# A change to a kernel

A Trainium2 kernel in raw Bass. Each change is traced through the code before it is run; then its result is given, and at the end why.

## The inputs

From the reference program:

~~~python
kernel_name = 'mk_gnn_resnorm_d2_gnn_r32_3bb84b'
~~~

The reference program's inputs, by name, type and shape:

~~~text
x: float32 [256, 768]
src: int32 [4096]
dst: int32 [4096]
L0_gnn_W1: float32 [768, 6144]
L0_gnn_a_src1: float32 [8, 768]
L0_gnn_a_dst1: float32 [8, 768]
L0_gnn_b1: float32 [6144]
L0_gnn_W2: float32 [6144, 768]
L0_gnn_a_src2: float32 [1, 768]
L0_gnn_a_dst2: float32 [1, 768]
L0_gnn_b2: float32 [768]
L1_gnn_W1: float32 [768, 1024]
L1_gnn_a_src1: float32 [4, 256]
L1_gnn_a_dst1: float32 [4, 256]
L1_gnn_b1: float32 [1024]
L1_gnn_g1: float32 [1024]
L1_gnn_be1: float32 [1024]
L1_gnn_Wr1: float32 [768, 1024]
L1_gnn_br1: float32 [1024]
L1_gnn_W2: float32 [1024, 768]
L1_gnn_a_src2: float32 [1, 768]
L1_gnn_a_dst2: float32 [1, 768]
L1_gnn_b2: float32 [768]
L1_gnn_g2: float32 [768]
L1_gnn_be2: float32 [768]
L1_gnn_Wr2: float32 [1024, 768]
L1_gnn_br2: float32 [768]
~~~

## The kernel

This version passes the check below. Parts that the changes do not touch are left out, as marked.

~~~python
from contextlib import ExitStack
import concourse.bass as bass
from concourse import mybir
ALU = mybir.AluOpType
ACT = mybir.ActivationFunctionType
F32 = mybir.dt.float32
F32R = mybir.dt.float32r
BF16 = mybir.dt.bfloat16
I32 = mybir.dt.int32
P = 128
N = 256
NT = N // P
D = 768
KD = D // P
H0 = 8
H1, C1 = 4, 256
HC = H1 * C1
KH = HC // P
E = 4096
ET = E // P
BANK = 512
SLOPE = 0.2
EPS = 1e-5
FAR = -1.0e30
CH = KD
RG = 3
POOL_CH = CH
DVE_CH = CH - POOL_CH
FIRST = 1
PHASES = 2 * H0
A_CONV2, A_GAT1A, A_GAT1B, A_GAT2 = H0, H0 + 1, H0 + 2, H0 + 3
HH = H1 // 2
HW = HH * C1
def block1_plan():
    plan = []
    pool, dve = POOL_CH * PHASES - FIRST, DVE_CH * PHASES + FIRST
    loads = [PHASES] * RG
    free_at = [("pool", pool - 4), ("pool", pool - 2), ("pool", pool)]
    used0 = CH * PHASES
    def group(what, part, k, width, who, slots, used):
        nonlocal pool, dve
        g = group.n % RG
        group.n += 1
        loads[g] += 1
# ... lines 45 to 55 left out
    group.n = 0
    slots_w = CH * D // HW
    wide = 4 * KD
    for i in range(0, wide, 3):
        slots, needs = [], []
        for j in range(i, i + 3):
            slots.append(j % slots_w)
            if j < slots_w:
                needs.append(used0 - CH + (HW * (j + 1) - 1) // D + 1)
            else:
                needs.append(used0 + j - slots_w + 1)
        half, k = divmod(i, KD)
        group("W1" if half < 2 else "Wr1", half % 2, k, HW, "dve" if i in (6, 9) else "pool", slots, needs)
    for i in range(0, 2 * KH, 2):
        slots, needs = [], []
        for j in (i, i + 1):
            slot = (j + 4) % CH
            slots.append(slot)
            if j < CH:
                lo, hi = D * slot // HW, (D * (slot + 1) - 1) // HW
                needs.append(used0 + max(max(m for m in range(wide) if m % slots_w == v)
# ... lines 77 to 81 left out
def build_gnn(nc, x, src, dst, b0_W1, b0_as1, b0_ad1, b0_b1, b0_W2, b0_as2, b0_ad2, b0_b2,
# ... lines 83 to 87 left out
    with ctx:
        def sb(name, shape, dt=F32):
            return ctx.enter_context(nc.sbuf_tensor(name, shape, dt))
        def sem(name):
            return ctx.enter_context(nc.semaphore(name))
# ... lines 93 to 124 left out
        PAIRS = NT * H1
# ... lines 126 to 149 left out
        def hot(t, which):
            at = ((t % per_home) * 2 + which) * N
            return hot_homes[t // per_home][:, at:at + N]
# ... lines 153 to 155 left out
        def ramp(t):
            return hot(t, 0) if t < ET else self_home[:, (t - ET) * N:(t - ET + 1) * N]
        iota_i = hs[:, 0:N].bitcast(I32)
        ramp_sum = hs[:, N:(1 + NT) * N]
        ps = ctx.enter_context(nc.psum_tensor("ps", [P, 8 * BANK], F32))
        PROJ, ACC = 0, 3 * BANK
        S_AT, T_AT = 6 * BANK, 7 * BANK
        NAT_AT = [0, 6 * BANK]
        X1T_AT = [3 * BANK, 5 * BANK]
        X1T_PARTS = [4, KD]
        H1_PART = KH // 2
        ELU_AT = [2 * BANK, 6 * BANK, 7 * BANK]
        AM_AT = [T_AT, S_AT + N]
        TOP_AT = T_AT + N
        XT_AT = 0
        B1_AT = 6 * BANK
        COUNT_AT = [6 * BANK, 6 * BANK + N]
        iota_ps = ps[:, T_AT:T_AT + N]
        ACT_RAMPS = 20
        COUNT_HALF = 16
        raw_full = [sem(f"raw_full{g}") for g in range(RG)]
        hi_done = sem("hi_done")
        lo_by = {"pool": sem("lo_pool"), "dve": sem("lo_dve")}
        chunk_used = sem("chunk_used")
        first_loaded = sem("first_loaded")
        x_loaded = sem("x_loaded")
        b2_loaded = sem("b2_loaded")
        edges_loaded = sem("edges_loaded")
        b1_loaded = sem("b1_loaded")
        rows_loaded = sem("rows_loaded")
        att_loaded = sem("att_loaded")
        half_set = sem("half_set")
        zeros_set = sem("zeros_set")
        consts = sem("consts")
# ... lines 190 to 197 left out
        ident_cast = sem("ident_cast")
        ramp_biased = sem("ramp_biased")
        hot_done = sem("hot_done")
        ramp_act_done = sem("ramp_act_done")
# ... lines 202 to 205 left out
        edge_counts_done = sem("edge_counts_done")
        counts_done = sem("counts_done")
        far_done = sem("far_done")
        b1_ps = sem("b1_ps")
# ... lines 210 to 220 left out
        a_dst_done = sem("a_dst_done")
        scores_bc = sem("scores_bc")
        masked = sem("masked")
        top_done = sem("top_done")
# ... lines 225 to 274 left out
        FIRST_PHASE = 0
        def slot_hi(c):
            return ring_hi[:, c * D:(c + 1) * D]
        def slot_lo(c):
            return ring_lo[:, c * D:(c + 1) * D]
        def raw_chunk(c):
            return raw[:, c // 2, (c % 2) * D:(c % 2 + 1) * D]
        def split_hi(eng, p, c, reused=True):
            if p is FIRST_PHASE and c == 0:
                eng.wait_ge(first_loaded, 16)
            elif c % 2 == 0 or p is FIRST_PHASE and c == 1:
                eng.wait_ge(raw_full[c // 2], 16 * p + 16)
            if reused:
                eng.wait_ge(chunk_used, CH * p + c - CH + 1)
            eng.activation(slot_hi(c), raw_chunk(c), ACT.Copy).then_inc(hi_done, 1)
        def lo_count(p, c):
            if c < POOL_CH and not (p is FIRST_PHASE and c < FIRST):
                return lo_by["pool"], POOL_CH * p + c + 1 - FIRST
            if c < FIRST:
                return lo_by["dve"], c + 1
            return lo_by["dve"], DVE_CH * p + c - POOL_CH + 1 + FIRST
        def split_lo(eng, p, c):
            eng.wait_ge(hi_done, CH * p + c + 1)
            eng.tensor_tensor(slot_lo(c), raw_chunk(c), slot_hi(c).bitcast(F32), ALU.subtract)\
               .then_inc(lo_count(p, c)[0], 1)
        def split_hi1(eng, q):
            if q["first"]:
                eng.wait_ge(raw_full[q["raw_group"]], q["full"])
            eng.wait_ge(chunk_used, q["used"])
            w = q["width"]
            eng.activation(ring_hi[:, q["ring_at"]:q["ring_at"] + w],
                           raw[:, q["raw_group"], q["raw_at"]:q["raw_at"] + w], ACT.Copy)\
               .then_inc(hi_done, 1)
        def split_lo1(eng, q):
            eng.wait_ge(hi_done, q["n"] + 1)
            w = q["width"]
            eng.tensor_tensor(ring_lo[:, q["ring_at"]:q["ring_at"] + w],
                              raw[:, q["raw_group"], q["raw_at"]:q["raw_at"] + w],
                              ring_hi[:, q["ring_at"]:q["ring_at"] + w].bitcast(F32), ALU.subtract)\
               .then_inc(lo_by[q["who"]], 1)
        def is_gat1(a):
            return isinstance(a, int) and a in (A_GAT1A, A_GAT1B)
        def heads_of(a):
            return HH if is_gat1(a) else 1
        def first_head(a):
            return HH * (a - A_GAT1A) if is_gat1(a) else 0
        def feat(t, a, i):
            if is_gat1(a):
                at = i * HC + (a - A_GAT1A) * HW
                return t[:, at:at + HW]
            return t[:, i * D:(i + 1) * D]
        def summed(a, i):
            if isinstance(a, int) and a == A_GAT2:
                return z[:, i * D:(i + 1) * D]
            return feat(hs, a, i)
        def source_at(a, i):
            if is_gat1(a):
                at = i * HC + (a - A_GAT1A) * HW
                return ps[:, at:at + HW]
            at = (ACC if isinstance(a, int) and a in (0, A_CONV2) else PROJ) + i * D
            return ps[:, at:at + D]
        def pT_at(a, k):
            return (2 - 2 * k + a - A_GAT1A) * BANK if is_gat1(a) else T_AT
        def s_at(a, k):
            return (a - A_GAT1A) * BANK + k * N if is_gat1(a) else S_AT
        def elu_at(h, q):
            if isinstance(h, int) and h == 0 and q == 0:
                return ACC
            return ELU_AT[q]
        def heads_before(a):
            return a if not isinstance(a, int) or a <= A_GAT1A else a + min(a - A_GAT1A, 2) * (HH - 1)
        def before(a):
            return 2 * heads_before(a)
        def in_block0(a):
            return not isinstance(a, int) or a < H0
        def projected(h):
            return CH if isinstance(h, int) and h == 0 else 2 * CH * h
        def late(a):
            return a - H0
        def before_late(a):
            return before(a) - 2 * H0
        def am_at(i):
            return ps[:, AM_AT[i]:AM_AT[i] + N]
        def x1T_part(t, i, part):
            k0, k1 = 0 if part == 0 else X1T_PARTS[0], X1T_PARTS[part]
            at = X1T_AT[i] + k0 * P
            return (t[:, k0:k1, i * P:(i + 1) * P],
                    ps[:, at:at + (k1 - k0) * P].rearrange("p (k n) -> p k n", n=P))
        def shift(i):
            at = NT * N + i * D
            return am[:].rearrange("p a b c -> p (a b c)")[:, at:at + D]
        def h1T_at(half_at, i):
            return (4 + 2 * i + half_at) * BANK
        def h1T_part(t, half_at, i):
            at = h1T_at(half_at, i)
            return (t[:, half_at * H1_PART:(half_at + 1) * H1_PART, i * P:(i + 1) * P],
                    ps[:, at:at + H1_PART * P].rearrange("p (k n) -> p k n", n=P))
        OUT_HALVES = (slice(0, D // 2), slice(D // 2, D))
        ON_ACT = [(0, 0), (2, 1), (3, 0)]
        def scaled_late(a):
            return isinstance(a, int) and a >= A_CONV2
        WT_AT = [T_AT, 2 * BANK]
        def tiles_before(a):
            return NT if a == A_GAT2 else 0
        def weights_tile(t, i):
            return (t[:, 0, :, i * P:(i + 1) * P],
                    ps[:, WT_AT[i]:WT_AT[i] + N].rearrange("p (j n) -> p j n", n=P))
        def pT_before(a):
            return heads_before(a) - (1 if isinstance(a, int) and a > A_CONV2 else 0)
        PASSES = 3
        def three(hi_a, lo_a, hi_b, lo_b):
            return ((hi_a, hi_b), (hi_a, lo_b), (lo_a, hi_b))
        @block.sync
        def _(sp):
            w1 = b0_W1.rearrange("(k p) (h c) -> p k h c", p=P, c=D)
            w2 = b0_W2.rearrange("(h k p) c -> p h k c", p=P, k=KD)
            def load(p, g, view):
                dst_ap = raw[:, g, :].rearrange("p (k c) -> p k c", k=2)
                sp.dma_start(dst_ap, view).then_inc(raw_full[g], 16)
            def load_phase(p, view):
                for g in range(RG):
                    sp.wait_ge(lo_by["pool"], POOL_CH * p - POOL_CH + 2 * (g + 1) - FIRST)
                    load(p, g, view(g))
            def w1_of(h):
                return lambda g: w1[:, 2 * g:2 * g + 2, bass.ds(h, 1), :].rearrange("p k h c -> p k (h c)")
            def w2_of(h):
                return lambda g: w2[:, bass.ds(h, 1), 2 * g:2 * g + 2, :].rearrange("p h k c -> p (h k) c")
# ... lines 402 to 404 left out
            for g in range(1, RG):
                load(0, g, w1_of(0)(g))
            sp.wait_ge(lo_by["dve"], FIRST)
            load_phase(1, w1_of(1))
            load_phase(2, w2_of(0))
# ... lines 410 to 448 left out
            def features_lo(a, tiles=range(NT)):
                for i in tiles:
                    pool.wait_ge(h_hi_done, 2 * a + i + 1)
                    pool.tensor_tensor(feat(h_lo, a, i), summed(a, i), feat(h_hi, a, i).bitcast(F32),
                                       ALU.subtract).then_inc(h_lo_done, 1)
            def phase_lo(p):
                for c in range(POOL_CH):
                    split_lo(pool, p, c)
            def head(h):
                phase_lo(2 * h)
                phase_lo(2 * h + 1)
# ... lines 460 to 525 left out
        def _(act):
            def load_att(n, a_src, a_dst, width, reused=True):
                if reused:
                    act.wait_ge(a_dst_done, 2 * n)
                for half_at, v in ((0, a_src), (1, a_dst)):
                    act.dma_start(att[:, half_at * width:(half_at + 1) * width], v.partition_broadcast(P))\
                       .then_inc(att_loaded, 16)
            def att_row(t, h):
                return t[bass.ds(h, 1), :]
            act.wait_ge(half_set, 1)
            act.activation(rstd[:, 0:1], half[:, :], ACT.Exp)
            act.dma_start(edges[:, 0, :], src.rearrange("(p t) -> p t", p=P)).then_inc(edges_loaded, 16)
            act.dma_start(edges[:, 1, :], dst.rearrange("(p t) -> p t", p=P)).then_inc(edges_loaded, 16)
            act.dma_start(b1_rows[:, :], b0_b1.rearrange("(t p) -> t p", p=P)).then_inc(b1_loaded, 16)
            def ramps(first, end):
                for t in range(first, end):
                    bias = edges_f[:, 0, t:t + 1] if t < ET else self_f[:, t - ET:t - ET + 1]
                    act.activation(ramp(t), iota[:, :], ACT.Relu, bias=bias).then_inc(ramp_act_done, 1)
            for b in range(3):
                act.wait_ge(xT_ps, b + 1)
                act.activation(xT_hi[:, 2 * b:2 * b + 2, :].rearrange("p k n -> p (k n)"),
                               ps[:, XT_AT + b * BANK:XT_AT + (b + 1) * BANK], ACT.Copy).then_inc(xT_hi_done, 1)
                if b == 0:
                    split_hi(act, FIRST_PHASE, 0, reused=False)
            load_att(0, b0_as1[0:1, :], b0_ad1[0:1, :], D, reused=False)
            split_hi(act, FIRST_PHASE, 1, reused=False)
            act.wait_ge(iota_cast, 2)
            act.wait_ge(self_cast, 1)
            ramps(ET, ET + NT)
            act.wait_ge(ramp_biased, 1)
            ramps(0, 6)
            split_hi(act, FIRST_PHASE, 2, reused=False)
            split_hi(act, FIRST_PHASE, 3, reused=False)
            ramps(6, 10)
            split_hi(act, FIRST_PHASE, 4, reused=False)
            split_hi(act, FIRST_PHASE, 5, reused=False)
            act.dma_start(rows_d[:, 3, :], b0_b2.partition_broadcast(P)).then_inc(b2_loaded, 16)
            ramps(10, 16)
            def features_copy(a, chunks, tile0=None, tiles=range(NT)):
                for i in tiles:
                    if i == 0 and tile0 is not None:
                        act.wait_ge(tile0_done, tile0)
                    elif i == 0 or tile0 is not None:
                        act.wait_ge(chunk_used, chunks)
                    act.activation(feat(hs, a, i), source_at(a, i), ACT.Copy).then_inc(hs_done, 1)
            def projected_hi(h):
                act.wait_ge(a_dst_done, 2 * h + 2)
                for i in range(NT):
                    act.activation(feat(h_hi, h, i), source_at(h, i), ACT.Copy).then_inc(h_hi_done, 1)
            def features_hi(a, tiles=range(NT)):
                for i in tiles:
                    if isinstance(a, int) and a == A_GAT2:
                        act.wait_ge(b2_added, i + 1)
                    else:
                        act.wait_ge(hs_done, 2 * late(a) + i + 1)
                    act.activation(feat(h_hi, a, i), summed(a, i), ACT.Copy).then_inc(h_hi_done, 1)
            def layer_norm(n, i, to, t):
                act.wait_ge(offset_done, ON_ACT.index((n, i)) + 1)
                act.activation(to, t, ACT.Identity, bias=offset[:, i:i + 1], scale=rstd[:, i:i + 1])\
                   .then_inc(act_normed, 1)
            y = [z[:, i * D:(i + 1) * D] for i in range(NT)]
            def exps(a):
                act.wait_ge(bias_done, 2 * a + 2)
                for k in range(first_head(a), first_head(a) + heads_of(a)):
                    for i in range(NT):
                        c = 2 * k + i
                        act.activation(e1[:, k, i, :], am[:, k, i, :], ACT.Exp, bias=bias1[:, c:c + 1])\
                           .then_inc(exps_done, 1)
                        act.activation(e2[:, k, i, :], am[:, k, i, :], ACT.Exp, bias=bias2[:, c:c + 1],
                                       scale=SLOPE).then_inc(exps_done, 1)
            def exps0(h):
                act.wait_ge(bias_done, 2 * h + 2)
                for i in (1, 0):
                    act.activation(e1[:, 0, i, :], am_at(i), ACT.Exp, bias=bias1[:, i:i + 1]).then_inc(e_done, 1)
                    act.activation(am_at(i), am_at(i), ACT.Exp, bias=bias2[:, i:i + 1], scale=SLOPE)\
                       .then_inc(e_done, 1)
            def weights_hi(a):
                for k in range(heads_of(a)):
                    act.wait_ge(pT_ps, pT_before(a) + k + 1)
                    at = pT_at(a, k)
                    act.activation(pT_hi[:, first_head(a) + k, :, :].rearrange("p j n -> p (j n)"),
                                   ps[:, at:at + 2 * N], ACT.Copy).then_inc(pT_hi_done, 1)
            def weights_tiles_hi(a):
                for i in range(NT):
                    act.wait_ge(wt_ps, tiles_before(a) + i + 1)
                    act.activation(*weights_tile(pT_hi, i), ACT.Copy).then_inc(wt_hi_done, 1)
            def elu(h):
                for q in range(3):
                    act.wait_ge(agg_done, 3 * h + q + 1)
                    for c in range(2):
                        t = 2 * q + c
                        at = elu_at(h, q) + c * N
                        act.activation(z[:, t * N:(t + 1) * N], ps[:, at:at + N], ACT.Relu,
                                       bias=b1_minus[:, bass.ds(KD * h + t, 1)], scale=-1.0).then_inc(elu_relu, 1)
                    if q >= 1:
                        elu_hi(h, q - 1)
                    act.wait_ge(elu_relu, 6 * h + 2 * q + 2)
                    pair = z[:, 2 * q * N:(2 * q + 2) * N]
                    act.activation(pair, pair, ACT.Exp, scale=-1.0).then_inc(elu_exp, 1)
                elu_hi(h, 2)
            def elu_hi(h, q):
                act.wait_ge(z_done, 6 * h + 2 * q + 2)
                at = elu_at(h, q)
                act.activation(zT_hi[:, 2 * q:2 * q + 2, :].rearrange("p k n -> p (k n)"),
                               ps[:, at:at + 2 * N], ACT.Copy, bias=-1.0).then_inc(z_hi_done, 1)
            def att_for(h, last=False):
                if last:
                    load_att(h, b0_as2[0:1, :], b0_ad2[0:1, :], D)
                else:
                    load_att(h, att_row(b0_as1, h), att_row(b0_ad1, h), D)
            def softmax_and_elu(h, last=False):
                projected_hi(h)
                exps0(h)
                att_for(h + 1, last)
                for c in range(4):
                    split_hi(act, 2 * h + 1, c)
                weights_hi(h)
                for c in (4, 5):
                    split_hi(act, 2 * h + 1, c)
                elu(h)
            def head(h, last=False):
                for c in range(CH):
                    split_hi(act, 2 * h, c)
                softmax_and_elu(h, last)
            for c in (0, 1):
                split_hi(act, 1, c)
            ramps(16, ACT_RAMPS)
            for c in range(2, CH):
                split_hi(act, 1, c)
            projected_hi(0)
            att_for(1)
            act.wait_ge(counted, NT)
            act.activation(ramp_sum, ps[:, COUNT_AT[0]:COUNT_AT[0] + NT * N], ACT.Copy).then_inc(ramps_copied, 1)
            for c in (0, 1, 2):
                split_hi(act, 2, c)
            exps0(0)
            split_hi(act, 2, 3)
            weights_hi(0)
            act.wait_ge(b1_ready, 2)
            elu(0)
            split_hi(act, 2, 4)
            split_hi(act, 2, 5)
            softmax_and_elu(1)
            with act.Fori(2, H0 - 1) as h:
                head(h)
# ... lines 671 to 673 left out
            def chunks_hi(first, end):
                for q in plan[first:end]:
                    split_hi1(act, q)
            for i in range(NT):
                features_copy(A_CONV2, CH * PHASES, tile0=1, tiles=(i,))
                features_hi(A_CONV2, tiles=(i,))
            chunks_hi(0, 3)
# ... lines 681 to 711 left out
            def h1_hi(half_at, i):
                act.wait_ge(h1T_ps, NT * half_at + i + 1)
                act.activation(*h1T_part(zT_hi, half_at, i), ACT.Copy).then_inc(h1T_hi_done, 1)
# ... lines 715 to 733 left out
        def _(pe):
            def pieces(i):
                return ((0, BANK, 0), (BANK, D, BANK)) if i == 0 else ((0, N, D), (N, D, 2 * BANK))
            def product(at, i, lhs_hi, lhs_lo, w_hi, w_lo, start, stop, bank2_wait=None, piece=None):
                last = None
                for n, (a, b) in enumerate(three(lhs_hi, lhs_lo, w_hi, w_lo)):
                    for lo, hi, to in pieces(i) if piece is None else pieces(i)[piece:piece + 1]:
                        if to == 2 * BANK and n == 0 and bank2_wait is not None:
                            pe.wait_ge(*bank2_wait)
                        last = pe.matmul(ps[:, at + to:at + to + hi - lo], a, b[:, lo:hi],
                                         start=start and n == 0 and to != D,
                                         stop=stop and n == PASSES - 1, skip_group_check=True)
                return last
            def chunk(p, c):
                pe.wait_ge(*lo_count(p, c))
            def node_tile(t, k, i):
                return t[:, k, i * P:(i + 1) * P]
            def keep_warm(times, at):
                for _ in range(times):
                    pe.matmul(ps[:, at:at + BANK], zeros[:, 0:P], zeros[:, :], start=True, stop=True)
            def project_chunk(p, h, c, loop=False, at=PROJ):
                chunk(p, c)
                for i in range(NT):
                    by_piece = c == 0 and i == 1 and loop
                    for piece in (0, 1) if by_piece else (None,):
                        wait = (z_lo_done, 3 * h - 2) if by_piece else None
                        last = product(at, i, node_tile(xT_hi, c, i), node_tile(xT_lo, c, i),
                                       slot_hi(c), slot_lo(c), c == 0, c == CH - 1, wait, piece=piece)
                last.then_inc(chunk_used, 1)
            def accumulate(p, h, c):
                if c % 2 == 0:
                    pe.wait_ge(z_lo_done, 3 * h + c // 2 + 1)
                chunk(p, c)
                for i in range(NT):
                    last = product(ACC, i, node_tile(zT_hi, c, i), node_tile(zT_lo, c, i),
                                   slot_hi(c), slot_lo(c), False, False)
                last.then_inc(chunk_used, 1)
            def scores(a):
                pe.wait_ge(a_src_done, before(a) + 2 * heads_of(a))
                for k in range(heads_of(a)):
                    for j in range(NT):
                        c, at = 2 * (first_head(a) + k) + j, s_at(a, k) + j * P
                        last = pe.transpose(ps[:, at:at + P], a_s[:, c:c + 1].to_broadcast([P, P]), ident[:, :])
                last.then_inc(scores_bc, 1)
            def weights(a):
                for k in range(heads_of(a)):
                    if scaled_late(a):
                        pe.wait_ge(p_done, before(a) + 2 * (k + 1))
                    else:
                        pe.wait_ge(norm_done, before(a) + 2 * (k + 1))
                    t = e2 if scaled_late(a) else am
                    for j in range(NT):
                        for i in range(NT):
                            at = pT_at(a, k) + j * N + i * P
                            last = pe.transpose(ps[:, at:at + P], t[:, first_head(a) + k, i, j * P:(j + 1) * P],
                                                ident[:, :])
                    last.then_inc(pT_ps, 1)
            def weights_tiles(a):
                for i in range(NT):
                    pe.wait_ge(p_done, before(a) + i + 1)
                    for j in range(NT):
                        last = pe.transpose(ps[:, WT_AT[i] + j * P:WT_AT[i] + (j + 1) * P],
                                            e2[:, 0, i, j * P:(j + 1) * P], ident[:, :])
                    last.then_inc(wt_ps, 1)
            def aggregate_T(h):
                pe.wait_ge(h_lo0_done, 2 * h + 2)
                pe.wait_ge(pT_lo_done, h + 1)
                for q in range(3):
                    for c in range(2):
                        ch = (2 * q + c) * P
                        at = elu_at(h, q) + c * N
                        for j in range(NT):
                            f = [feat(t, 0, j)[:, ch:ch + P] for t in (h_hi, h_lo)]
                            for n, (a, b) in enumerate(three(*f, pT_hi[:, 0, j, :], pT_lo[:, 0, j, :])):
                                last = pe.matmul(ps[:, at:at + N], a, b,
                                                 start=c == 0 and j == 0 and n == 0,
                                                 stop=j == NT - 1 and n == PASSES - 1, skip_group_check=True)
                    last.then_inc(agg_done, 1)
            def aggregate(a):
                pe.wait_ge(h_lo_done, 2 * late(a) + 2)
                for i in range(NT):
                    pe.wait_ge(wt_lo_done, tiles_before(a) + i + 1)
                    for j in range(NT):
                        w = [t[:, 0, j, i * P:(i + 1) * P] for t in (pT_hi, pT_lo)]
                        for n, (l, r) in enumerate(three(*w, feat(h_hi, a, j), feat(h_lo, a, j))):
                            for lo, hi in ((0, BANK), (BANK, D)):
                                last = pe.matmul(ps[:, NAT_AT[i] + lo:NAT_AT[i] + hi], l, r[:, lo:hi],
                                                 start=j == 0 and n == 0, stop=j == NT - 1 and n == PASSES - 1)
                    last.then_inc(nat_done, 1)
# ... lines 823 to 832 left out
            pe.wait_ge(b1_loaded, 16)
            pe.transpose(ps[:, B1_AT:B1_AT + H0 * KD], b1_rows[:, :], ident[0:H0 * KD, 0:H0 * KD])\
              .then_inc(b1_ps, 1)
            for c in range(CH):
                if c % 2 == 0:
                    pe.wait_ge(xT_lo_done, c // 2 + 1)
                project_chunk(FIRST_PHASE, 0, c, at=ACC)
            def count_edges(first, end):
                for t in range(first, end):
                    pe.wait_ge(hot_done, t + 1)
                    if t < ACT_RAMPS:
                        pe.wait_ge(ramp_act_done, NT + t + 1)
                    else:
                        pe.wait_ge(ramp_dve_done, t - ACT_RAMPS + 1)
                    for i in range(NT):
                        last = pe.matmul(ps[:, COUNT_AT[i]:COUNT_AT[i] + N], hot(t, 1)[:, i * P:(i + 1) * P],
                                         ramp(t), start=t == 0 and i == 0, stop=t == ET - 1, skip_group_check=True)
                        if t == ET - 1:
                            last.then_inc(counted, 1)
            def count_loops():
                pe.wait_ge(ident_cast, 1)
                pe.wait_ge(ramp_act_done, NT)
                for i in range(NT):
                    pe.matmul(ps[:, COUNT_AT[i]:COUNT_AT[i] + N], ident_b, ramp(ET + i),
                              start=False, stop=False, skip_group_check=True)
            for c in range(CH):
                if c == 2:
                    pe.wait_ge(b1_ready, 2)
                    count_edges(0, COUNT_HALF)
                if c == 3:
                    count_loops()
                    count_edges(COUNT_HALF, ET)
                if c == 4:
                    pe.wait_ge(counts_done, 1)
                    scores(0)
                project_chunk(1, 1, c)
            weights(0)
            def clear_acc(b):
                pe.matmul(ps[:, ACC + b * BANK:ACC + (b + 1) * BANK], zeros[:, 0:P], zeros[:, :],
                          start=True, stop=False, skip_group_check=True)
            pe.wait_ge(h_lo0_done, NT)
            clear_acc(1)
            clear_acc(2)
            aggregate_T(0)
            pe.wait_ge(z_lo_done, 1)
            clear_acc(0)
            def rest_of_head(h):
                for c in range(CH):
                    if c == 1:
                        pe.wait_ge(z_lo_done, 3 * h)
                        scores(h)
                    if c == 5:
                        weights(h)
                    accumulate(2 * h, h - 1, c)
                aggregate_T(h)
            rest_of_head(1)
            with pe.Fori(2, H0) as h:
                for c in range(CH):
                    project_chunk(2 * h - 1, h, c, loop=True)
                rest_of_head(h)
            def last_accumulate(c, i, piece=None):
                return product(ACC, i, node_tile(zT_hi, c, i), node_tile(zT_lo, c, i), slot_hi(c), slot_lo(c),
                               False, c == CH - 1, piece=piece)
            for c in range(CH):
                if c % 2 == 0:
                    pe.wait_ge(z_lo_done, 3 * (H0 - 1) + c // 2 + 1)
                chunk(PHASES - 1, c)
                last = last_accumulate(c, 0)
            last.then_inc(tile0_done, 1)
            for c in range(CH):
                last_accumulate(c, 1, piece=1)
            pe.wait_ge(hs_done, 2 * late(A_CONV2) + 1)
            for c in range(CH):
                last_accumulate(c, 1, piece=0).then_inc(chunk_used, 1)
            pe.wait_ge(z_lo_done, 3 * H0)
# ... lines 908 to 916 left out
            def transpose_x1(i):
                if i == 0:
                    pe.wait_ge(act_normed, 1)
                else:
                    pe.wait_ge(x1_done, 1)
                for k in range(KD):
                    at = X1T_AT[i] + k * P
                    last = pe.transpose(ps[:, at:at + P], x_sb[:, i, k * P:(k + 1) * P], ident[:, :])
                    if k + 1 in X1T_PARTS:
                        last.then_inc(x1T_ps, 1)
# ... lines 927 to 941 left out
            def narrow_product(q, at, i, **more):
                pe.wait_ge(lo_by[q["who"]], q["lo"])
                k, w = q["k"], q["ring_at"]
                return product(at, i, node_tile(zT_hi, k, i), node_tile(zT_lo, k, i),
                               ring_hi[:, w:w + D], ring_lo[:, w:w + D], k == 0, k == KH - 1, **more)
# ... lines 947 to 977 left out
            def transpose_h1(half_at, i):
                pe.wait_ge(h1_done, NT * half_at + i + 1)
                for k in range(H1_PART):
                    at = h1T_at(half_at, i) + k * P
                    ch = i * HC + (half_at * H1_PART + k) * P
                    last = pe.transpose(ps[:, at:at + P], z[:, ch:ch + P], ident[:, :])
                last.then_inc(h1T_ps, 1)
# ... lines 985 to 1017 left out
            for q in wr2[:H1_PART]:
                if q["k"] == 1:
                    scores(A_GAT2)
                for i in range(NT):
                    if q["k"] == H1_PART - 1 and i == 1:
                        weights_tiles(A_GAT2)
                    last = narrow_product(q, 3 * BANK, i)
                last.then_inc(chunk_used, 1)
            aggregate(A_GAT2)
            for q in wr2[H1_PART:]:
                last = narrow_product(q, 3 * BANK, 0)
            last.then_inc(tile0_done, 1)
            for q in wr2[H1_PART:]:
                last = narrow_product(q, 3 * BANK, 1, piece=1)
            last.then_inc(own_bank_done, 1)
            pe.wait_ge(r2_added, 1)
            for q in wr2[H1_PART:]:
                narrow_product(q, 3 * BANK, 1, piece=0).then_inc(chunk_used, 1)
        @block.vector
        def _(dve):
            def input_lo(b):
                dve.wait_ge(xT_hi_done, b + 1)
                dve.tensor_tensor(xT_lo[:, 2 * b:2 * b + 2, :].rearrange("p k n -> p (k n)"),
                                  ps[:, XT_AT + b * BANK:XT_AT + (b + 1) * BANK],
                                  xT_hi[:, 2 * b:2 * b + 2, :].rearrange("p k n -> p (k n)").bitcast(F32),
                                  ALU.subtract).then_inc(xT_lo_done, 1)
            dve.wait_ge(iota_ready, 1)
            dve.tensor_copy(iota_ps, iota_i).then_inc(iota_cast, 1)
            dve.tensor_copy(iota[:, :], iota_i).then_inc(iota_cast, 1)
            dve.wait_ge(self_ready, 1)
            dve.tensor_copy(self_f[:, :], self_i[:, :]).then_inc(self_cast, 1)
            dve.wait_ge(consts, 2)
            dve.tensor_copy(ident_b, ident[:, :]).then_inc(ident_cast, 1)
            dve.wait_ge(edges_loaded, 32)
            dve.tensor_copy(edges_f[:, :, :], edges[:, :, :]).then_inc(edges_cast, 1)
            dve.wait_ge(edges_cast, 1)
            dve.tensor_scalar(edges_f[:, 0, :], edges_f[:, 0, :], -1.0, 1.0, ALU.mult, ALU.add)\
               .then_inc(ramp_biased, 1)
            input_lo(0)
            split_lo(dve, FIRST_PHASE, 0)
            input_lo(1)
            input_lo(2)
            dve.wait_ge(b1_ps, 1)
            dve.tensor_scalar(b1_plus[:, :], ps[:, B1_AT:B1_AT + H0 * KD], 1.0, None, ALU.add).then_inc(b1_ready, 1)
            dve.tensor_scalar(b1_minus[:, :], ps[:, B1_AT:B1_AT + H0 * KD], -1.0, None, ALU.mult)\
               .then_inc(b1_ready, 1)
            dve.wait_ge(iota_cast, 1)
            dve.wait_ge(ramp_biased, 1)
            for t in range(ET):
                dve.tensor_scalar(hot(t, 1), iota_ps, edges_f[:, 1, t:t + 1], None, ALU.is_equal)\
                   .then_inc(hot_done, 1)
                if t >= ACT_RAMPS:
                    dve.tensor_scalar(ramp(t), iota_ps, edges_f[:, 0, t:t + 1], 0.0, ALU.add, ALU.max)\
                       .then_inc(ramp_dve_done, 1)
            def dots(a, t, half_at, done, tiles=range(NT)):
                n = heads_of(a)
                w, row = (C1, HC) if n > 1 else (D, D)
                junk = (e1, e2)[half_at][:].rearrange("p a b c -> p (a b c)")
                for i in tiles:
                    if half_at == 0 and in_block0(a):
                        dve.wait_ge(chunk_used, projected(a))
                    elif half_at == 0:
                        dve.wait_ge(hs_done, 2 * late(a) + i + 1)
                    of = source_at(a, i) if in_block0(a) else feat(hs, a, i)
                    for k in range(first_head(a), first_head(a) + n):
                        at = (k * NT + i) * w if n > 1 else i * D
                        dve.tensor_tensor_reduce(junk[:, at:at + w],
                                                 of[:, (k - first_head(a)) * w:(k - first_head(a) + 1) * w],
                                                 att[:, half_at * row + k * w:half_at * row + (k + 1) * w],
                                                 1.0 - SLOPE if in_block0(a) and half_at else 1.0, 0.0,
                                                 ALU.mult, ALU.add, t[:, 2 * k + i:2 * k + i + 1])\
                           .then_inc(done, 1)
            def add_b2(i):
                dve.tensor_tensor(summed(A_GAT2, i), feat(hs, A_GAT2, i), rows_d[:, 0, :], ALU.add)\
                   .then_inc(b2_added, 1)
            def both_dots(a, between=()):
                pairs = a + 1 if not isinstance(a, int) or a < A_GAT1B else a
                dve.wait_ge(att_loaded, 32 * pairs)
                if isinstance(a, int) and a in (A_CONV2, A_GAT1A, A_GAT2):
                    for i in range(NT):
                        if a == A_GAT2 and i == 0:
                            dve.wait_ge(hs_done, 2 * late(a) + 1)
                            add_b2(0)
                        dots(a, a_s, 0, a_src_done, tiles=(i,))
                        dots(a, a_d, 1, a_dst_done, tiles=(i,))
                        for q in between if i == 0 else ():
                            split_lo1(dve, q)
                else:
                    dots(a, a_s, 0, a_src_done)
                    dots(a, a_d, 1, a_dst_done)
            def maxima(a):
# ... lines 1109 to 1111 left out
                dve.wait_ge(a_dst_done, upto)
                dve.wait_ge(scores_bc, a + 1)
                dve.tensor_scalar(a_d2[:, small], a_d[:, small], SLOPE, None, ALU.mult)
                for k in range(heads_of(a)):
# ... lines 1116 to 1129 left out
                def greater(g, k, i):
                    dve.wait_ge(exps_done, 2 * before_late(a) + 4 * k + 2 * (i + 1))
                    dve.tensor_tensor(e1[:, g, i, :], e1[:, g, i, :], e2[:, g, i, :], ALU.max)\
                       .then_inc(emax_done, 1)
# ... lines 1134 to 1136 left out
                    for i in () if by_tile else range(NT):
                        greater(g, k, i)
                    for i in range(NT):
                        c = 2 * g + i
                        if by_tile:
                            greater(g, k, i)
                        dve.wait_ge(emax_done, before_late(a) + 2 * k + i + 1)
                        dve.scalar_tensor_tensor(e2[:, g, i, :], e1[:, g, i, :], 1.0, counts[:, i, :], ALU.mult,
                                                 ALU.mult, accum_out=zsum[:, c:c + 1]).then_inc(p_done, 1)
            def dots0(h):
                dve.wait_ge(att_loaded, 32 * (h + 1))
                dots(h, a_s, 0, a_src_done)
                dots(h, a_d, 1, a_dst_done, tiles=(0,))
                dve.wait_ge(scores_bc, h + 1)
                dots(h, a_d, 1, a_dst_done, tiles=(1,))
            def masked_maxima(h):
                for i in range(NT):
                    dve.tensor_tensor_reduce(am_at(i), ps[:, S_AT:S_AT + N], far[:, i, :], 1.0, -3.0e38,
                                             ALU.add, ALU.max, ps[:, TOP_AT + i:TOP_AT + i + 1]).then_inc(masked, 1)
                dve.wait_ge(masked, 2 * h + 2)
                dve.wait_ge(a_dst_done, 2 * h + 2)
                top = ps[:, TOP_AT:TOP_AT + NT]
                d = a_d[:, 0:NT]
                dve.scalar_tensor_tensor(cap1[:, :], top, -SLOPE, d, ALU.mult, ALU.add).then_inc(cap_done, 1)
                dve.scalar_tensor_tensor(cap2[:, :], top, -1.0, d, ALU.mult, ALU.subtract).then_inc(cap_done, 1)
                dve.wait_ge(cap_done, 2 * h + 2)
                dve.scalar_tensor_tensor(bias1[:, 0:NT], top, -1.0, cap1[:, :], ALU.mult, ALU.min)\
                   .then_inc(bias_done, 1)
                dve.scalar_tensor_tensor(bias2[:, 0:NT], top, -SLOPE, cap2[:, :], ALU.mult, ALU.min)\
                   .then_inc(bias_done, 1)
            def projected_lo(h):
                dve.wait_ge(h_hi_done, 2 * h + NT)
                for i in range(NT):
                    dve.tensor_tensor(feat(h_lo, h, i), source_at(h, i), feat(h_hi, h, i).bitcast(F32),
                                      ALU.subtract).then_inc(h_lo0_done, 1)
            def normalised(h):
                for n, i in enumerate((1, 0)):
                    dve.wait_ge(e_done, 4 * h + 2 * n + 2)
                    dve.tensor_tensor(am_at(i), am_at(i), e1[:, 0, i, :], ALU.max).then_inc(e_max_done, 1)
                    dve.wait_ge(e_max_done, 2 * h + n + 1)
                    dve.scalar_tensor_tensor(am_at(i), am_at(i), 1.0, counts[:, i, :], ALU.mult, ALU.mult,
                                             accum_out=zsum[:, i:i + 1]).then_inc(p_done, 1)
                inverse_sums(h)
                dve.wait_ge(rz_done, h + 1)
                for i in range(NT):
                    dve.tensor_scalar(am[:, 0, i, :], am_at(i), rz[:, i:i + 1], None, ALU.mult)\
                       .then_inc(norm_done, 1)
            def inverse_sums(a):
                dve.wait_ge(p_done, before(a) + 2 * heads_of(a))
                small = slice(2 * first_head(a), 2 * (first_head(a) + heads_of(a)))
                dve.reciprocal(rz[:, small], zsum[:, small]).then_inc(rz_done, 1)
            def weights_lo(a):
                for k in range(heads_of(a)):
                    dve.wait_ge(pT_hi_done, pT_before(a) + k + 1)
                    at = pT_at(a, k)
                    g = first_head(a) + k
                    dve.tensor_tensor(pT_lo[:, g, :, :].rearrange("p j n -> p (j n)"), ps[:, at:at + 2 * N],
                                      pT_hi[:, g, :, :].rearrange("p j n -> p (j n)").bitcast(F32),
                                      ALU.subtract).then_inc(pT_lo_done, 1)
            def weights_tiles_lo(a):
                for i in range(NT):
                    dve.wait_ge(wt_hi_done, tiles_before(a) + i + 1)
                    to, transposed = weights_tile(pT_lo, i)
                    dve.tensor_tensor(to, transposed, weights_tile(pT_hi, i)[0].bitcast(F32), ALU.subtract)\
                       .then_inc(wt_lo_done, 1)
            def elu(h):
                for q in range(3):
                    if q >= 1:
                        elu_lo(h, q - 1)
                    dve.wait_ge(elu_exp, 3 * h + q + 1)
                    for c in range(2):
                        t = 2 * q + c
                        at = elu_at(h, q) + c * N
                        dve.scalar_tensor_tensor(ps[:, at:at + N], ps[:, at:at + N],
                                                 b1_plus[:, bass.ds(KD * h + t, 1)], z[:, t * N:(t + 1) * N],
                                                 ALU.add, ALU.max).then_inc(z_done, 1)
                elu_lo(h, 2)
            def elu_lo(h, q):
                dve.wait_ge(z_hi_done, 3 * h + q + 1)
                at = elu_at(h, q)
                hi = zT_hi[:, 2 * q:2 * q + 2, :].rearrange("p k n -> p (k n)")
                dve.scalar_tensor_tensor(zT_lo[:, 2 * q:2 * q + 2, :].rearrange("p k n -> p (k n)"),
                                         ps[:, at:at + 2 * N], -1.0, hi.bitcast(F32), ALU.add, ALU.subtract)\
                   .then_inc(z_lo_done, 1)
            both_dots(0)
            bank = ps[:, COUNT_AT[0]:COUNT_AT[0] + NT * N].rearrange("p (i n) -> p i n", n=N)
            sums = ramp_sum.rearrange("p (i n) -> p i n", n=N)
            dve.wait_ge(ramps_copied, 1)
            dve.scalar_tensor_tensor(bank[:, :, 1:N], sums[:, :, 0:N - 1], -2.0, bank[:, :, 1:N],
                                     ALU.mult, ALU.add).then_inc(bends_done, 1)
            dve.wait_ge(bends_done, 1)
            dve.tensor_tensor(bank[:, :, 2:N], bank[:, :, 2:N], sums[:, :, 0:N - 2], ALU.add)\
               .then_inc(edge_counts_done, 1)
            dve.wait_ge(edge_counts_done, 1)
            dve.tensor_scalar(far[:, :, :], bank, 0.0, FAR, ALU.is_equal, ALU.mult).then_inc(far_done, 1)
            dve.tensor_copy(counts[:, :, :], bank).then_inc(counts_done, 1)
            dve.wait_ge(far_done, 1)
            def softmax_and_elu(h):
                dots0(h)
                masked_maxima(h)
                projected_lo(h)
                normalised(h)
                weights_lo(h)
                elu(h)
            dve.wait_ge(scores_bc, 1)
            masked_maxima(0)
            projected_lo(0)
            normalised(0)
            weights_lo(0)
            elu(0)
            softmax_and_elu(1)
            with dve.Fori(2, H0) as h:
                softmax_and_elu(h)
            def layer_mean(n, i, parts):
                dve.wait_ge(stats_done, parts)
                dve.bn_aggr(mv[:, i, :], stats[:, i, :, :]).then_inc(aggr_done, 1)
                dve.wait_ge(aggr_done, NT * n + i + 1)
                if (n, i) in ON_ACT:
                    dve.tensor_scalar(minus_mean[:, i:i + 1], mv[:, i, 0:1], -1.0, None, ALU.mult)\
                       .then_inc(minus_mean_done, 1)
                if n == 2:
                    dve.tensor_scalar(ve[:, i:i + 1], mv[:, i, 1:2], rz2[:, i:i + 1], EPS, ALU.mult, ALU.add)\
                       .then_inc(ve_done, 1)
                else:
                    dve.tensor_scalar(ve[:, i:i + 1], mv[:, i, 1:2], EPS, None, ALU.add).then_inc(ve_done, 1)
            def layer_stats(n, i, t, width):
                part = width // 2
                for s in range(2):
                    dve.bn_stats(stats[:, i, s, :], t[:, s * part:(s + 1) * part]).then_inc(stats_done, 1)
                layer_mean(n, i, 2 * (NT * n + i + 1))
            mine = [q for q in plan if q["who"] == "dve"]
            both_dots(A_CONV2)
            maxima(A_CONV2)
            normalise(A_CONV2)
# ... lines 1271 to 1275 left out
            def x1_lo(i, part):
                dve.wait_ge(x1T_hi_done, 2 * i + part + 1)
                to, transposed = x1T_part(xT_lo, i, part)
                dve.tensor_tensor(to, transposed, x1T_part(xT_hi, i, part)[0].bitcast(F32), ALU.subtract)\
                   .then_inc(x1T_lo_done, 1)
# ... lines 1281 to 1295 left out
            def columns(half_at):
                return slice(half_at * HW, (half_at + 1) * HW)
            def residual(half_at):
                dve.wait_ge(chunk_used, plan[(3 + half_at) * KD - 1]["n"] + 1)
                dve.wait_ge(h_lo_done, 2 * late(A_GAT1A + half_at) + 2)
                for i in range(NT):
                    at = 4 * BANK + i * HC + half_at * HW
                    dve.tensor_tensor(hs[:, at - 4 * BANK:at - 4 * BANK + HW], ps[:, at:at + HW],
                                      rows_hc[:, 3, columns(half_at)], ALU.add).then_inc(r_added, 1)
# ... lines 1305 to 1315 left out
            def biased_half(half_at, i):
                a = A_GAT1A + half_at
                dve.wait_ge(nat_done, 2 * NT + i + 1 - NT * (1 - half_at))
                for k in range(first_head(a), first_head(a) + HH):
                    dve.scalar_tensor_tensor(y1[i][:, k * C1:(k + 1) * C1],
                                             ps[:, i * HC + k * C1:i * HC + (k + 1) * C1],
                                             rz[:, 2 * k + i:2 * k + i + 1], rows_hc[:, 0, k * C1:(k + 1) * C1],
                                             ALU.mult, ALU.add).then_inc(biased, 1)
                dve.wait_ge(biased, NT + HH * (NT * half_at + i + 1))
                dve.bn_stats(stats[:, i, half_at, :], y1[i][:, columns(half_at)]).then_inc(stats_done, 1)
# ... lines 1326 to 1344 left out
            def h1_lo(half_at, i):
                dve.wait_ge(h1T_hi_done, NT * half_at + i + 1)
                to, transposed = h1T_part(zT_lo, half_at, i)
                dve.tensor_tensor(to, transposed, h1T_part(zT_hi, half_at, i)[0].bitcast(F32), ALU.subtract)\
                   .then_inc(h1T_lo_done, 1)
# ... lines 1350 to 1414 left out
INPUTS = ["x", "src", "dst"] \
# ... lines 1416 to 1418 left out
def kernel(**inputs):
# ... lines 1420 to 1424 left out
    for name in INPUTS:
        a = np.ascontiguousarray(inputs[name])
        arrays[f"in_{name}"] = a
        args.append(nc.dram_tensor(f"in_{name}", a.shape, mybir.dt.from_np(a.dtype), kind="ExternalInput").ap())
    out = nc.dram_tensor("out", (N, D), F32, kind="ExternalOutput").ap()
# ... lines 1430 to 1433 left out
~~~

## The check

Each version is built for the chip and then run in the instruction-level simulator with its race detector on. The run must end, and the outputs must be finite and agree with the reference within bounds. A version can fail by a data race, a semaphore race, a deadlock, NaN or inf, wrong values, a read of memory that it has not written, or a refusal by the build. The simulator fills memory that was never written with NaN and refuses most reads of bytes that still belong to an earlier tile.

## Change 1, to the kernel above

~~~diff
--- before.py
+++ after.py
@@ -26,7 +26,7 @@
 RG = 3
 POOL_CH = CH
 DVE_CH = CH - POOL_CH
-FIRST = 1
+FIRST = 2
 PHASES = 2 * H0
 A_CONV2, A_GAT1A, A_GAT1B, A_GAT2 = H0, H0 + 1, H0 + 2, H0 + 3
 HH = H1 // 2
@@ -168,10 +168,10 @@
         AM_AT = [T_AT, S_AT + N]
         TOP_AT = T_AT + N
         XT_AT = 0
-        B1_AT = 6 * BANK
-        COUNT_AT = [6 * BANK, 6 * BANK + N]
-        iota_ps = ps[:, T_AT:T_AT + N]
-        ACT_RAMPS = 20
+        B1_AT = T_AT
+        COUNT_AT = [T_AT, T_AT + N]
+        iota_ps = ps[:, S_AT:S_AT + N]
+        ACT_RAMPS = 26
         COUNT_HALF = 16
         raw_full = [sem(f"raw_full{g}") for g in range(RG)]
         hi_done = sem("hi_done")
@@ -547,20 +547,19 @@
                                ps[:, XT_AT + b * BANK:XT_AT + (b + 1) * BANK], ACT.Copy).then_inc(xT_hi_done, 1)
                 if b == 0:
                     split_hi(act, FIRST_PHASE, 0, reused=False)
+            split_hi(act, FIRST_PHASE, 1, reused=False)
             load_att(0, b0_as1[0:1, :], b0_ad1[0:1, :], D, reused=False)
-            split_hi(act, FIRST_PHASE, 1, reused=False)
             act.wait_ge(iota_cast, 2)
             act.wait_ge(self_cast, 1)
             ramps(ET, ET + NT)
-            act.wait_ge(ramp_biased, 1)
-            ramps(0, 6)
             split_hi(act, FIRST_PHASE, 2, reused=False)
             split_hi(act, FIRST_PHASE, 3, reused=False)
-            ramps(6, 10)
+            act.wait_ge(ramp_biased, 1)
+            ramps(0, 4)
             split_hi(act, FIRST_PHASE, 4, reused=False)
             split_hi(act, FIRST_PHASE, 5, reused=False)
             act.dma_start(rows_d[:, 3, :], b0_b2.partition_broadcast(P)).then_inc(b2_loaded, 16)
-            ramps(10, 16)
+            ramps(4, 10)
             def features_copy(a, chunks, tile0=None, tiles=range(NT)):
                 for i in tiles:
                     if i == 0 and tile0 is not None:
@@ -649,8 +648,11 @@
                 softmax_and_elu(h, last)
             for c in (0, 1):
                 split_hi(act, 1, c)
-            ramps(16, ACT_RAMPS)
-            for c in range(2, CH):
+            ramps(10, 17)
+            for c in (2, 3):
+                split_hi(act, 1, c)
+            ramps(17, ACT_RAMPS)
+            for c in (4, 5):
                 split_hi(act, 1, c)
             projected_hi(0)
             att_for(1)
@@ -862,8 +864,6 @@
                 if c == 3:
                     count_loops()
                     count_edges(COUNT_HALF, ET)
-                if c == 4:
-                    pe.wait_ge(counts_done, 1)
                     scores(0)
                 project_chunk(1, 1, c)
             weights(0)
@@ -876,16 +876,16 @@
             aggregate_T(0)
             pe.wait_ge(z_lo_done, 1)
             clear_acc(0)
-            def rest_of_head(h):
+            def rest_of_head(h, scores_at=1):
                 for c in range(CH):
-                    if c == 1:
+                    if c == scores_at:
                         pe.wait_ge(z_lo_done, 3 * h)
                         scores(h)
                     if c == 5:
                         weights(h)
                     accumulate(2 * h, h - 1, c)
                 aggregate_T(h)
-            rest_of_head(1)
+            rest_of_head(1, scores_at=3)
             with pe.Fori(2, H0) as h:
                 for c in range(CH):
                     project_chunk(2 * h - 1, h, c, loop=True)
@@ -1149,6 +1149,11 @@
                 dots(h, a_d, 1, a_dst_done, tiles=(0,))
                 dve.wait_ge(scores_bc, h + 1)
                 dots(h, a_d, 1, a_dst_done, tiles=(1,))
+            def softmax(h):
+                masked_maxima(h)
+                projected_lo(h)
+                normalised(h)
+                weights_lo(h)
             def masked_maxima(h):
                 for i in range(NT):
                     dve.tensor_tensor_reduce(am_at(i), ps[:, S_AT:S_AT + N], far[:, i, :], 1.0, -3.0e38,
@@ -1219,6 +1224,7 @@
                                          ps[:, at:at + 2 * N], -1.0, hi.bitcast(F32), ALU.add, ALU.subtract)\
                    .then_inc(z_lo_done, 1)
             both_dots(0)
+            projected_lo(0)
             bank = ps[:, COUNT_AT[0]:COUNT_AT[0] + NT * N].rearrange("p (i n) -> p i n", n=N)
             sums = ramp_sum.rearrange("p (i n) -> p i n", n=N)
             dve.wait_ge(ramps_copied, 1)
@@ -1233,18 +1239,17 @@
             dve.wait_ge(far_done, 1)
             def softmax_and_elu(h):
                 dots0(h)
-                masked_maxima(h)
-                projected_lo(h)
-                normalised(h)
-                weights_lo(h)
+                softmax(h)
                 elu(h)
             dve.wait_ge(scores_bc, 1)
             masked_maxima(0)
-            projected_lo(0)
             normalised(0)
             weights_lo(0)
+            both_dots(1)
             elu(0)
-            softmax_and_elu(1)
+            dve.wait_ge(scores_bc, 2)
+            softmax(1)
+            elu(1)
             with dve.Fori(2, H0) as h:
                 softmax_and_elu(h)
             def layer_mean(n, i, parts):
~~~

### Trace

1. The hunks in order.
 - `FIRST` goes from 1 to 2: it enters `lo_count`, the sync-queue waits and the block 1 plan counts (`lo_pool`, `lo_dve`).
 - PSUM: `B1_AT` and `COUNT_AT` move from bank 6 to bank 7, `iota_ps` from bank 7 to bank 6; `ACT_RAMPS` goes from 20 to 26.
 - ACT prologue: `split_hi` of chunk 1 goes ahead of `load_att(0)`; the ramps are regrouped as 0..3 and 4..9.
 - ACT later: ramps 10..16 and 17..25 are interleaved with `split_hi(act, 1, c)`.
 - PE: `pe.wait_ge(counts_done, 1)` goes, and `scores(0)` moves to c == 3.
 - PE: `rest_of_head(1, scores_at=3)`.
 - DVE: a new `softmax(h)`; `projected_lo(0)` moves up; `both_dots(1)` runs before `elu(0)`; head 1 is unrolled.

2. `FIRST`, consumer side. `lo_count(FIRST_PHASE, c)` with FIRST = 2:
 - c = 0: `c < POOL_CH` holds, but the `not (...)` is false, so `c < FIRST` gives (lo_dve, 1).
 - c = 1: by the same route, (lo_dve, 2). Before the change it was (lo_pool, 6*0+1+1-1 = 1).
 - c = 2: (lo_pool, 1); c = 5: (lo_pool, 4).
 - Phase 1, c = 0: (lo_pool, 5).
 PE runs `project_chunk(FIRST_PHASE, 0, c, at=ACC)` for c = 0..5, and each begins with `pe.wait_ge(*lo_count(p, c))`. PE therefore needs lo_dve >= 2 at c = 1. The sync queue also runs `sp.wait_ge(lo_by["dve"], FIRST)`, now 2, before `load_phase(1, ...)`.

3. `FIRST`, producer side. Who raises lo_dve to 2? The vector prologue is printed without a gap from `def input_lo` to the ramps: `input_lo(0)`, `split_lo(dve, FIRST_PHASE, 0)`, `input_lo(1)`, `input_lo(2)`, then the b1 operations and the hot loop. One literal `split_lo` with c = 0 is there, and no hunk adds c = 1. The hunk line offsets (0, 0, 0, -1, +2, 0, 0, +5, +6) account for every added and removed line, so nothing else in that block has changed. DVE's contribution stays at 1.

4. Could a later DVE instruction supply it? The only other DVE source is `split_lo1` with `q["who"] == "dve"`, in block 1 after all heads, so it sits behind `both_dots(0)`. Its wait in `dots(0, ...)` is `dve.wait_ge(chunk_used, projected(0))` = 6. chunk_used reaches 1 after chunk 0; chunk 1 is what PE is held on. DVE cannot get there.

5. Could the pool queue supply it? Its prologue for phase 0 is left out. `split_lo` increments `lo_count(p, c)[0]`, so a pool call with c = 1 would now raise lo_dve. The counts fix pool's phase 0 increments of lo_pool at `POOL_CH - FIRST` = 4, which c = 2..5 supply in either case. A prologue written with FIRST starts at 2 and nothing writes `slot_lo(1)`. One written with a literal 1 would raise lo_dve from pool, gated by hi_done >= 2, while DVE's increment is gated by hi_done >= 1 with no order between the two; PE's wait for lo_dve >= 1 could then be met by either increment. That would be a semaphore race instead. The unseen line decides only which failure occurs; a prologue parameterised by FIRST fits the other uses of that name.

6. Following the hang: PE stops at lo_dve >= 2 with the value at 1. ACT passes its phase 0 splits (`reused=False`) and ramps 0..9, then `split_hi(act, 1, 0)` waits for raw_full[0] >= 32, which needs the sync queue's load, and that stands on lo_dve >= 2 as well. DVE finishes its hot loop and stands on chunk_used >= 6. All of them wait for ever.

7. Bank swap. The bias transpose writes bank 7, DVE reads it and increments b1_ready, and PE waits for `b1_ready` 2 before `count_edges(0, COUNT_HALF)` starts the counts there. That closes. Does `scores(0)` overwrite `iota_ps` in bank 6 too early? `count_edges(16, 32)` ahead of it waits for hot_done 32 and ramp_dve_done 32-26 = 6, which are all the DVE reads. The keep-warm calls are in left-out lines, so their bank is not known.

8. The removed `counts_done` wait. `scores(0)` no longer touches the counts' bank. `masked_maxima(0)` overwrites bank 7 (am_at(0)) after the copy into `counts` on the same DVE queue. The Trainium skill's VectorE page says that the next operation does not start until the pipe empties, except that one that is not held starts earlier, and that this is no visibility fence for a read after a write; this pair is a read followed by a write. For the SBUF read of `counts` in `normalised(0)`, the waits on `masked`, then ACT's `e_done`, come in between.

9. Ramps: ET+NT, then 4+6+7+9 = 26 = ACT_RAMPS. The first half of the counts needs ramps 0..15, issued before `split_hi` of phase 1 chunk 2; the second half needs up to 25, issued after chunk 3, whose chunk_used target is 4, from phase 0. No cycle from this hunk.

10. DVE reorder. `projected_lo(0)` waits for h_hi_done 2, ACT's `projected_hi(0)` waits for a_dst_done 2, and that comes from `both_dots(0)` just ahead. `both_dots(1)` needs att_loaded 64, from `att_for(1)` after a_dst_done 2, and chunk_used 12, from phase 1. `scores(1)` at c = 3 waits for z_lo_done 3 and a_src_done 4; the DVE queue gives the dots first and `elu(0)` after. It closes.

11. Weighing: the missing split of phase 0's chunk 1 is certain in the printed vector block and is met early, at PE's second chunk. The forecast is a hang on lo_dve >= 2; a semaphore race on lo_dve is the lesser alternative, if the unseen pool prologue covers chunk 1. The other hunks close no cycle of waits on the printed lines.

Verdict before the run: it deadlocks (chance of passing: 5 in 100).

### Result

The version deadlocked.

~~~text
DeadlockException: Deadlock detected!
simulate(): machine quiescent with 47 timeline(s) still parked — deadlock:
  core 0 I-1046: parked on SemWait { wait: SyncWait { sync_type: semaphore, id: 105, ant_name: Some("lo_dve"), wait_mode: sem_ge_imm, wait_value: Some(2), wait_reg: None }, receive_overhead_ns: 29 }
  core 0 I-208: parked on SemWait { wait: SyncWait { sync_type: semaphore, id: 103, ant_name: Some("hi_done"), wait_mode: sem_ge_imm, wait_value: Some(7), wait_reg: None }, receive_overhead_ns: 35 }
~~~

## Why change 1 failed

Another version passed the same check. Against the failing version:

~~~diff
--- before.py
+++ after.py
@@ -1057,6 +1057,7 @@
             split_lo(dve, FIRST_PHASE, 0)
             input_lo(1)
             input_lo(2)
+            split_lo(dve, FIRST_PHASE, 1)
             dve.wait_ge(b1_ps, 1)
             dve.tensor_scalar(b1_plus[:, :], ps[:, B1_AT:B1_AT + H0 * KD], 1.0, None, ALU.add).then_inc(b1_ready, 1)
             dve.tensor_scalar(b1_minus[:, :], ps[:, B1_AT:B1_AT + H0 * KD], -1.0, None, ALU.mult)\
@@ -1237,6 +1238,7 @@
             dve.tensor_scalar(far[:, :, :], bank, 0.0, FAR, ALU.is_equal, ALU.mult).then_inc(far_done, 1)
             dve.tensor_copy(counts[:, :, :], bank).then_inc(counts_done, 1)
             dve.wait_ge(far_done, 1)
+            dve.wait_ge(counts_done, 1)
             def softmax_and_elu(h):
                 dots0(h)
                 softmax(h)
~~~

The change sets `FIRST = 2`, so `lo_count(FIRST_PHASE, 1)` names `lo_by["dve"]` with count 2 instead of `lo_pool` with count 1. The printed vector prologue still holds a single `split_lo(dve, FIRST_PHASE, 0)`, so `lo_dve` stops at 1.

PE's `chunk(p, c)` for chunk 1 waits for 2, and so does the sync queue's `sp.wait_ge(lo_by["dve"], FIRST)` before `load_phase(1, w1_of(1))`. The message's I-1046 is parked on `lo_dve` >= 2; it is likely one of these two. Without that load, ACT's `split_hi(act, 1, 0)` lacks `raw_full[0]` >= 32, and `hi_done` stays at 6. The I-208 wait for `hi_done` >= 7 equals `CH * p + c + 1` at p = 1, c = 0, which is likely the pool's `split_lo`. DVE cannot help later: `dots` waits for `chunk_used` 6 and PE has completed only chunk 0.

The added `split_lo(dve, FIRST_PHASE, 1)` cures this: it writes `slot_lo(1)` and supplies the second increment. The other added line, `dve.wait_ge(counts_done, 1)`, is only one more wait and raises no semaphore, so it has no part in curing the deadlock.

The rule is the code's own: each count in `lo_count` needs a matching increment from the engine it names. A chip would hang too; the Trainium skill's page on debugging hangs lists unsatisfiable semaphore waits as a cause.

The trace in hindsight. Steps 2 and 3 decided it: a wait for `lo_dve` 2 against one printed producer. Step 4 rightly closed the block 1 source behind `chunk_used` 6, and step 6 gave the chain through `raw_full[0]` >= 32, which fits the parked `hi_done` wait of 7 (6*1+0+1). The run stopped before it could test step 8, which accepted the loss of the `counts_done` wait; the passing version waits for `counts_done` on DVE before `masked_maxima(0)`, and whether it would pass without that wait is not shown.

Step 5 rested on the left-out pool prologue and offered two outcomes. The result settles it: a pool `split_lo` of chunk 1 would have raised `lo_dve` to 2, yet the wait stayed parked. The semaphore race it named therefore did not occur. Step 7 left open the bank of the keep-warm calls, which this run does not settle.

To carry over. When a constant moves a work item from one engine's semaphore count to another's, check that the receiving engine's instruction stream really issues that item, because a producer written with a literal index does not follow the constant.
